# A change to a kernel

A Trainium2 kernel in Tile for eight cores. Each change is traced through the code before it is run; then its result is given, and at the end why.

## The inputs

From the reference program:

~~~python
kernel_name = 'mk_decoder_postln_d1_seqx_r4_56c701'
~~~

The reference program's inputs, by name, type and shape, before any split over the cores:

~~~text
x: bfloat16 [1, 2048, 256]
ctx_1024: bfloat16 [1, 1601, 256]
L0_attn_Wq: bfloat16 [64, 256]
L0_attn_Wk: bfloat16 [64, 256]
L0_attn_Wv: bfloat16 [64, 256]
L0_attn_Wo: bfloat16 [256, 64]
L0_xattn_Wq: bfloat16 [256, 1024]
L0_xattn_Wkv: bfloat16 [256, 2048]
L0_xattn_Wout: bfloat16 [1024, 256]
L0_xattn_bout: bfloat16 [256]
L0_ffn_w1_w: bfloat16 [1024, 256]
L0_ffn_w1_s: bfloat16 [1024]
L0_ffn_w2_w: bfloat16 [1024, 256]
L0_ffn_w2_s: bfloat16 [1024]
L0_ffn_h1_w: bfloat16 [1024, 1024]
L0_ffn_h1_s: bfloat16 [1024]
L0_ffn_h2_w: bfloat16 [1024, 1024]
L0_ffn_h2_s: bfloat16 [1024]
L0_ffn_w3_w: bfloat16 [256, 1024]
L0_ffn_w3_s: bfloat16 [256]
~~~

## The kernel

This version passes the check below.

~~~python
import numpy as np
import concourse.bass as bass
import concourse.tile as tile
from concourse import mybir
from concourse.expressions import smin
from concourse.libnrt import ArmIdentity, get_dma_mask_from_physical
BF = mybir.dt.bfloat16
F32 = mybir.dt.float32
AF = mybir.ActivationFunctionType
OP = mybir.AluOpType
ET = mybir.EngineType
AX = ("core_a", "core_b", "hbm")
NCTX = 1601
D = 256
H = 1024
ROWS = 256
CORES = 128
def _bf16(v):
    b = (int(np.float32(v).view(np.uint32)) + 0x8000) & 0xFFFF0000
    return float(np.uint32(b).view(np.float32))
EDEN = (_bf16(1e-6), _bf16(1e-6 - _bf16(1e-6)))
def input_shard_spec():
    return {"x": (None, AX, None), "L0_xattn_Wkv": (AX, None)}
def _table():
    t = np.zeros((8, 16), np.float32)
    for r in range(8):
        t[r, 0:8] = np.arange(8) < r
        t[r, 8] = -float(256 * r - min(256 * r, NCTX - 256))
        t[r, 9] = float(NCTX - 256 * r)
    return t
def kernel(tc, ins, outs):
    nc = tc.nc
    out = outs[0]
    x, ctx = ins["x"], ins["ctx_1024"]
    wq, wk, wv, wo = (ins["L0_attn_W" + c] for c in "qkvo")
    xwkv, xwout, xbout = ins["L0_xattn_Wkv"], ins["L0_xattn_Wout"], ins["L0_xattn_bout"]
    w1, w2, h1, h2, w3 = (ins["L0_ffn_%s_w" % n] for n in ("w1", "w2", "h1", "h2", "w3"))
    s1, s2, sh1, sh2, s3 = (ins["L0_ffn_%s_s" % n] for n in ("w1", "w2", "h1", "h2", "w3"))
    dep_sync = mybir.DependencyInfo(mybir.DependencyClass.Sync, mybir.DependencyReason.DATA)
    table = nc.inline_tensor(_table(), name="rank_table")
    with (
        tc.sbuf_pool(name="sb", bufs=1) as sb,
        tc.psum_pool(name="ps", bufs=1) as pp,
        tc.manual_schedule(engines={ET.PE, ET.Activation, ET.DVE, ET.Pool, ET.SP}),
    ):
        def bank(i, name, dt=F32):
            return pp.tile([128, 512 if dt == F32 else 1024], dt, name=name, tag="b%d" % i, bufs=1)
        def T(shape, dt, name, **kw):
            return sb.tile(shape, dt, name=name, **kw)
        def transpose(dst, src, n=128):
            nc.tensor.transpose(dst, src, ident[:, 0:n])
        dif = T([128, 2, ROWS], F32, "dif")
        nc.gpsimd.iota(dif[:], pattern=[[-128, 2], [1, ROWS]], base=0, channel_multiplier=-1,
                       allow_small_or_imprecise_dtypes=True)
        xo = T([128, 2, D], BF, "xo")
        nc.sync.dma_start(out=xo[:], in_=x[0].rearrange("(j p) d -> p j d", p=128))
        wn = T([128, 3, D], BF, "wn")
        for i, w in enumerate((wk, wv, wq)):
            nc.sync.dma_start(out=wn[0:64, i, :], in_=w[:, :])
        xwv = T([32, H], BF, "xwv")
        nc.gpsimd.dma_start(out=xwv[:], in_=xwkv[:, H : 2 * H])
        xwo = T([128, 8, D], BF, "xwo")
        def load_xwo(eng, a, b):
            eng.dma_start(out=xwo[:, a:b, :], in_=xwout[a * 128 : b * 128, :].rearrange("(b p) d -> p b d", p=128))
        load_xwo(nc.gpsimd, 0, 2)
        load_xwo(nc.gpsimd, 2, 4)
        load_xwo(nc.sync, 4, 8)
        won = T([128, 2, 128], BF, "won")
        nc.sync.dma_start(out=won[:, :, 0:64], in_=wo[:, :].rearrange("(j p) k -> p j k", p=128))
        win = [T([128, 8, D], BF, "win%d" % i) for i in range(2)]
        def load_win(i, a, b):
            return nc.sync.dma_start(out=win[i][:, a:b, :], in_=(w1, w2)[i][a * 128 : b * 128, :].rearrange(
                "(b p) d -> p b d", p=128))
        load_win(0, 0, 2)
        load_win(1, 0, 2)
        zt = T([128, 512], BF, "zt")
        nc.vector.memset(zt[:], 0.0)
        eps = T([128, 1], F32, "eps")
        nc.vector.memset(eps[:], 1e-5)
        junk = T([128, 1], F32, "junk")
        nc.scalar.activation(junk[:], eps[:], AF.Exp)
        pid = nc.scalar.partition_id()
        tab = T([128, 16], F32, "tab")
        nc.scalar.dma_start(out=tab[:], in_=table[bass.ds(pid, 1), :].to_broadcast([128, 16]))
        ctxa = T([128, 2, D], BF, "ctxa")
        nc.vector.memset(wn[64:128], 0.0)
        ident = T([128, 128], BF, "ident")
        nc.vector.tensor_scalar(ident[:], dif[:, 0, 0:128], 0.0, None, op0=OP.is_equal)
        kf = T([128, 2, 128], BF, "kf")
        nc.vector.memset(kf[:, :, 64:128], 0.0)
        vo = T([128, 2, 65], BF, "vo")
        nc.vector.memset(vo[:, :, 64:65], 1.0)
        c128 = T([128, 128], BF, "c128")
        nc.vector.memset(c128[:], 1.0 / 128)
        ones = T([128, 128], BF, "ones")
        nc.vector.memset(ones[:], 1.0)
        nc.vector.memset(won[:, :, 64:128], 0.0)
        xwvT = T([128, 384], BF, "xwvT")
        nc.vector.memset(xwvT[:, 256:384], 0.0)
        qT = T([128, ROWS], BF, "qT")
        nc.vector.memset(qT[64:128, :], 0.0)
        imask = T([128, 8, 128], BF, "imask")
        nc.vector.memset(imask[:], 0.0)
        ex = T([128, 8, 66], BF, "ex")
        nc.vector.memset(ex[64:128, :, :], 0.0)
        bo = T([128, D], BF, "bo")
        nc.vector.memset(bo[:], 0.0)
        scn = T([128, 128], BF, "scn")
        nc.vector.memset(scn[:], 0.0)
        woT = T([65, D + 1], BF, "woT")
        eden = T([128, D + 1], BF, "eden")
        tri = T([128, 128], BF, "tri")
        mhalf = T([128, 1], F32, "mhalf")
        nc.gpsimd.memset(mhalf[:], -0.5)
        nc.sync.dma_start(out=bo[0:1, :], in_=xbout[None, :])
        exc = T([128, 8, 2], BF, "exc")
        M = T([128, 2, D], BF, "M")
        every = [T([128, 8, D], BF, "every%d" % j) for j in range(2)]
        pw = bank(7, "pw")
        def warm(n, cols=128):
            for _ in range(n):
                nc.tensor.matmul(pw[:, 0:cols], zt[:, 0:128], zt[:, 0:cols], start=True, stop=True)
        with tc.collective(
            replica_groups=[list(range(8))], shared_outs=[ex[:], exc[:], M[:]], sems=3
        ) as cc:
            warm(4, 512)
            warm(1)
            xoT = T([128, 2, ROWS], BF, "xoT")
            wT = T([128, 3, 2, 64], BF, "wT")
            px_ = [bank(k, "px_%d" % k, BF) for k in range(2)]
            pwT = [bank(2 + i, "pwT%d" % i, BF) for i in range(3)]
            def wtrans(i):
                for k in range(2):
                    transpose(pwT[i][:, k * 64 : k * 64 + 64], wn[:, i, k * 128 : k * 128 + 128], 64)
                nc.scalar.copy(wT[:, i].rearrange("p k c -> p (k c)"), pwT[i][:, 0:128])
            for k in range(2):
                for j in range(2):
                    transpose(px_[k][:, j * 128 : j * 128 + 128], xo[:, j, k * 128 : k * 128 + 128])
                nc.vector.tensor_copy(xoT[:, k, :], px_[k][:, 0:256])
            wtrans(0)
            nc.scalar.dma_start(out=ctxa[:], in_=ctx[0, bass.ds(smin(pid * 256, NCTX - 256), 256), :].rearrange(
                "(j p) d -> p j d", p=128))
            warm(2, 176)
            wtrans(1)
            pk, pv = bank(5, "pk"), bank(6, "pv")
            for j in range(2):
                o = pk[:, j * 64 : j * 64 + 64]
                nc.tensor.matmul(o, c128[:], ones[:, 0:64], start=True, stop=False)
                for k in range(2):
                    nc.tensor.matmul(o, xoT[:, k, j * 128 : j * 128 + 128], wT[:, 0, k, :],
                                     start=False, stop=(k == 1))
            warm(1, 160)
            ke = T([128, 128], F32, "ke")
            nc.scalar.activation(ke[:], pk[:, 0:128], AF.Exp, bias=-1.0)
            for j in range(2):
                for k in range(2):
                    nc.tensor.matmul(pv[:, j * 64 : j * 64 + 64], xoT[:, k, j * 128 : j * 128 + 128],
                                     wT[:, 1, k, :], start=(k == 0), stop=(k == 1))
            nc.vector.memset(eden[:], 0.0)
            nc.vector.memset(eden[0:2, D : D + 1], EDEN[1])
            nc.vector.memset(eden[0:1, D : D + 1], EDEN[0])
            nc.vector.memset(woT[:], 0.0)
            nc.vector.memset(woT[64:65, D : D + 1], 1.0)
            nc.scalar.copy(vo[:, :, 0:64], pv[:, 0:128].rearrange("p (j c) -> p j c", j=2))
            nc.vector.scalar_tensor_tensor(kf[:, :, 0:64], ke[:].rearrange("p (j c) -> p j c", j=2), 1.0,
                                           pk[:, 0:128].rearrange("p (j c) -> p j c", j=2),
                                           op0=OP.min, op1=OP.max)
            wtrans(2)
            pxw = bank(3, "pxw", BF)
            for ib in range(8):
                nc.tensor.transpose(pxw[:, ib * 32 : ib * 32 + 32], xwv[:, ib * 128 : ib * 128 + 128],
                                    ident[0:32, 0:32])
            nc.scalar.copy(xwvT[:, 0:256], pxw[:, 0:256])
            pS = bank(2, "pS")
            for j in range(2):
                nc.tensor.matmul(pS[:, 0:65], kf[:, j, :], vo[:, j, :], start=(j == 0), stop=(j == 1))
            rm = T([128, 2], BF, "rm")
            nc.vector.tensor_scalar(rm[:], dif[:, :, 0], tab[:, 8:9], None, op0=OP.is_le)
            pay = T([64, 66], BF, "pay")
            nc.gpsimd.memset(pay[:], 0.0)
            paid = nc.vector.tensor_copy(pay[:, 0:65], pS[0:64, 0:65])
            nc.vector.tensor_scalar(tri[:], dif[:, 0, 0:128], 0.0, None, op0=OP.is_ge)
            sel = T([128, 2, ROWS], BF, "sel")
            nc.vector.tensor_scalar(sel[:], dif[:], tab[:, 8:9], None, op0=OP.is_equal)
            nc.gpsimd.tensor_tensor(imask[:, :, 0:64], ident[:, 0:64].unsqueeze(1).to_broadcast([128, 8, 64]),
                                    tab[:, 0:8].unsqueeze(2).to_broadcast([128, 8, 64]), op=OP.mult)
            cc.remote_dma_broadcast_einops(ex[0:64], pay[:], remote_sem=cc.sems[0], repeat="R p f -> S p R f")
            cc.wait_inc(cc.sems[0], 16, acquire=[ex[:]])
            def behind(load, inst):
                tc.add_manual_dep(load.ins, inst.ins.name, dep_sync, reason="the send goes first")
            pM = bank(3, "pM")
            def m_rows(bs):
                for ib in bs:
                    nc.tensor.matmul(pM[:, 0:256], xwvT[:, ib * 32 : ib * 32 + 128], xwo[:, ib, :],
                                     start=(ib == 0), stop=(ib == 7))
            pq = [bank(j, "pq%d" % j) for j in range(2)]
            qe = [T([64, 128], F32, "qe%d" % j) for j in range(2)]
            for j in range(2):
                o = pq[j][0:64, 0:128]
                nc.tensor.matmul(o, c128[:, 0:64], ones[:], start=True, stop=False)
                for k in range(2):
                    nc.tensor.matmul(o, wT[:, 2, k, :], xoT[:, k, j * 128 : j * 128 + 128],
                                     start=False, stop=(k == 1))
                nc.scalar.activation(qe[j][:], pq[j][0:64, 0:128], AF.Exp, bias=-1.0)
            nc.scalar.activation(junk[:], eps[:], AF.Sqrt)
            m_rows(range(0, 8))
            pkT = bank(4, "pkT", BF)
            for j in range(2):
                transpose(pkT[:, j * 128 : j * 128 + 128], kf[:, j, :])
            kT = T([128, ROWS], BF, "kT")
            for j in range(2):
                nc.vector.scalar_tensor_tensor(qT[0:64, j * 128 : j * 128 + 128], qe[j][:], 1.0,
                                               pq[j][0:64, 0:128], op0=OP.min, op1=OP.max)
            nc.vector.tensor_copy(kT[:], pkT[:, 0:256])
            mine = T([32, D], BF, "mine")
            mined = nc.vector.tensor_copy(mine[:], pM[0:32, 0:256])
            cc.remote_dma_broadcast_einops(M[:], mine[:], remote_sem=cc.sems[2],
                                           repeat="R (q b) d -> S (R q) b d", sizes={"b": 2})
            cc.wait_inc(cc.sems[2], 16, acquire=[M[:]])
            for i in range(2):
                behind(load_win(i, 2, 4), mined)
            for i, w in enumerate((s1, s2, sh1, sh2)):
                nc.sync.dma_start(out=scn[8 * i : 8 * i + 8, :], in_=w.rearrange("(b p) -> b p", p=128))
            cperm = ctxa[:].rearrange("p j (c b) -> p j b c", b=2)
            pc = bank(1, "pc")
            ctxT = T([128, 2, 2, ROWS], BF, "ctxT")
            def pc_mm(b):
                for j in range(2):
                    nc.tensor.matmul(pc[:, b * 256 : b * 256 + 256], cperm[:, j, b], sel[:, j, :],
                                     start=(j == 0), stop=(j == 1))
            psum_c = bank(6, "psum_c")
            for b in range(2):
                for j in range(2):
                    nc.tensor.matmul(psum_c[:, b : b + 1], cperm[:, j, b], rm[:, j : j + 1],
                                     start=(j == 0), stop=(j == 1))
            payc = T([128, 2], BF, "payc")
            nc.vector.tensor_copy(payc[:], psum_c[:, 0:2])
            cc.remote_dma_broadcast_einops(exc[:], payc[:], remote_sem=cc.sems[1], repeat="R p f -> S p R f")
            cc.wait_inc(cc.sems[1], 16, acquire=[exc[:]])
            thr = T([128, 1], F32, "thr")
            nc.vector.tensor_tensor(thr[:], tab[:, 9:10], dif[:, 0, 0:1], op=OP.add)
            late = T([128, ROWS], BF, "late")
            nc.gpsimd.tensor_scalar(late[:], dif[:, 0, :], thr[:], None, op0=OP.is_ge)
            pwo = bank(2, "pwo", BF)
            for j in range(2):
                transpose(pwo[:, j * 128 : j * 128 + 128], won[:, j, :])
            nc.vector.tensor_copy(woT[0:64, 0:D], pwo[0:64, 0:D])
            pa0, pa1 = bank(5, "pa0"), bank(0, "pa1")
            aT = T([128, 3, 128], BF, "aT")
            nc.tensor.matmul(pa0[:, 0:128], kT[:, 0:128], qT[:, 0:128], start=True, stop=True)
            nc.tensor.matmul(pa1[:, 0:128], kT[:, 0:128], qT[:, 128:256], start=True, stop=True)
            nc.tensor.matmul(pa1[:, 128:256], kT[:, 128:256], qT[:, 128:256], start=True, stop=True)
            nc.vector.tensor_tensor(aT[:, 0, :], pa0[:, 0:128], tri[:], op=OP.mult)
            pP = bank(4, "pP")
            for r in range(8):
                nc.tensor.matmul(pP[:, 0:65], imask[:, r, :], ex[:, r, 0:65], start=(r == 0), stop=(r == 7))
            S = T([128, 65], BF, "S")
            nc.vector.tensor_copy(S[:], pP[:, 0:65])
            nc.vector.tensor_copy(aT[:, 1, :], pa1[:, 0:128])
            nc.vector.tensor_tensor(aT[:, 2, :], pa1[:, 128:256], tri[:], op=OP.mult)
            pc_mm(0)
            pc_mm(1)
            nc.scalar.copy(ctxT[:, 0], pc[:, 0:512].rearrange("p (b s) -> p b s", b=2))
            banks_w = {(0, 0): 2, (1, 0): 1, (0, 1): 6, (1, 1): 5, (0, 2): 2, (1, 2): 1, (0, 3): 6, (1, 3): 5}
            w1T = T([128, 2, H], BF, "w1T")
            w2T = T([128, 2, H], BF, "w2T")
            def glu_weights(i, q, out_dve=False, by=nc.vector.tensor_copy):
                p = bank(banks_w[i, q], "pww", BF)
                for k in range(2):
                    for o in range(2):
                        transpose(p[:, k * 256 + o * 128 : k * 256 + o * 128 + 128],
                                  win[i][:, 2 * q + o, k * 128 : k * 128 + 128])
                args = (w1T, w2T)[i][:, :, q * 256 : q * 256 + 256], p[:, 0:512].rearrange("p (k o) -> p k o", k=2)
                if out_dve:
                    return lambda: by(*args)
                nc.scalar.copy(*args)
            pn = [bank((6, 5)[j], "pn%d" % j) for j in range(2)]
            po = [bank((4, 0)[j], "po%d" % j) for j in range(2)]
            def eden_mm(j):
                nc.tensor.matmul(po[j][:, 0 : D + 1], ones[:], eden[:], start=True, stop=False)
            nc.tensor.matmul(pn[0][0:65, 0:128], S[:], qT[:, 0:128], start=True, stop=False)
            nc.tensor.matmul(pn[0][0:65, 0:128], vo[:, 0, :], aT[:, 0, :], start=False, stop=True)
            eden_mm(0)
            glu_weights(0, 0)
            nc.tensor.matmul(pn[1][0:65, 0:128], S[:], qT[:, 128:256], start=True, stop=False)
            for t in range(2):
                nc.tensor.matmul(pn[1][0:65, 0:128], vo[:, t, :], aT[:, 1 + t, :], start=False, stop=(t == 1))
            meanT = T([128, 2], F32, "meanT")
            nT = [T([65, 128], BF, "nT%d" % j) for j in range(2)]
            eden_mm(1)
            for j in range(2):
                nc.vector.tensor_copy(nT[j][:], pn[j][0:65, 0:128])
                if j == 0:
                    nc.vector.tensor_reduce(meanT[:], exc[:].rearrange("p r c -> p c r"),
                                            axis=mybir.AxisListType.X, op=OP.add)
                nc.tensor.matmul(po[j][:, 0 : D + 1], nT[j][:], woT[:], start=False, stop=True)
        s3b = T([128, D], BF, "s3b")
        nc.sync.dma_start(out=s3b[:], in_=s3[None, :].to_broadcast([128, D]))
        h1T = T([128, 8, H], BF, "h1T")
        h2T = T([128, 8, H], BF, "h2T")
        w3T = T([128, 8, D], BF, "w3T")
        for w, wT_, a, b in ((w1, w1T, 512, 768), (w2, w2T, 512, 768), (w1, w1T, 768, 1024), (w2, w2T, 768, 1024),
                             (h1, h1T, 0, 256), (h1, h1T, 256, 512), (h1, h1T, 512, 1024),
                             (h2, h2T, 0, 512), (h2, h2T, 512, 1024)):
            nc.sync.dma_start_transpose(out=wT_[:, :, a:b], in_=w[a:b, :])
        nc.sync.dma_start_transpose(out=w3T[:], in_=w3[:, :])
        def mean_rows():
            for b in range(2):
                nc.gpsimd.tensor_scalar(ctxT[:, 1, b, :], late[:], meanT[:, b : b + 1], 1.0 / NCTX,
                                        op0=OP.mult, op1=OP.mult)
        x1 = [T([128, D], F32, "x1_%d" % j) for j in range(2)]
        z = [T([128, D], F32, "z%d" % j) for j in range(2)]
        x2 = T([128, 2, D], BF, "x2")
        x2T = T([128, 2, ROWS], BF, "x2T")
        e1, rs, sg, sg2, cv, v, g, av, mw = ([T([128, 1], F32, "%s%d" % (n, j)) for j in range(2)] for n in (
            "e1", "rs", "sg1", "sg2", "cv", "v", "g", "av", "mw"))
        mv, st = {}, {}
        def bn_st(src, tag):
            st[tag] = T([128, 6], F32, tag + "st")
            nc.vector.bn_stats(st[tag][:], src)
        def bn_ag(tag):
            mv[tag] = T([128, 2], F32, tag + "mv")
            nc.vector.bn_aggr(mv[tag][:], st[tag][:])
            return mv[tag][:, 1:2]
        def bn(src, tag, between=None):
            bn_st(src, tag)
            if between:
                between()
            return bn_ag(tag)
        def rsqrt_pool(dst, var, add):
            nc.vector.tensor_scalar(dst[:], var, add, None, op0=OP.add)
            nc.gpsimd.tensor_tensor(dst[:], dst[:], mhalf[:], op=OP.pow)
        def x1_(j):
            nc.vector.scalar_tensor_tensor(x1[j][:], xo[:, j, :], po[j][:, D : D + 1], po[j][:, 0:D],
                                           op0=OP.mult, op1=OP.add)
        def e1_(j):
            nc.scalar.activation(e1[j][:], po[j][:, D : D + 1], AF.Square, scale=float(np.sqrt(1e-5)))
        def px_stats(j):
            bn_st(px[j][:, 0:256], "p%d" % j)
            bn_ag("p%d" % j)
            nc.vector.tensor_scalar(g[j][:], mv["p%d" % j][:, 1:2], 1e-5, None, op0=OP.add)
        def sigma(j):
            nc.scalar.activation(sg[j][:], mv["a%d" % j][:, 1:2], AF.Sqrt, bias=e1[j][:])
            nc.scalar.activation(sg2[j][:], sg[j][:], AF.Copy, scale=2.0 / D)
        def cov(j):
            a = mv["a%d" % j]
            nc.vector.tensor_tensor(v[j][:], a[:, 1:2], e1[j][:], op=OP.add)
            nc.vector.scalar_tensor_tensor(z[j][:], x1[j][:], a[:, 0:1], px[j][:, 0:256], op0=OP.subtract,
                                           op1=OP.mult, accum_out=cv[j][:])
            nc.vector.scalar_tensor_tensor(av[j][:], v[j][:], g[j][:], a[:, 1:2], op0=OP.mult, op1=OP.add)
        def sigma2(j):
            nc.scalar.activation(rs[j][:], cv[j][:], AF.Sqrt, scale=sg2[j][:], bias=av[j][:])
            nc.scalar.activation(mw[j][:], mv["p%d" % j][:, 0:1], AF.Identity, scale=sg[j][:],
                                 bias=mv["a%d" % j][:, 0:1])
        def x2_(j):
            nc.vector.scalar_tensor_tensor(z[j][:], px[j][:, 0:256], sg[j][:], x1[j][:], op0=OP.mult, op1=OP.add)
            nc.vector.reciprocal(rs[j][:], rs[j][:])
            nc.vector.tensor_scalar(x2[:, j, :], z[j][:], mw[j][:], rs[j][:], op0=OP.subtract, op1=OP.mult)
        def x2T_(j, b, act):
            js = slice(j * 128, j * 128 + 128)
            pt = bank(b, "pt%d" % j, BF)
            for k in range(2):
                transpose(pt[:, k * 128 : k * 128 + 128], x2[:, j, k * 128 : k * 128 + 128])
            (nc.scalar.copy if act else nc.vector.tensor_copy)(x2T[:, :, js], pt[:, 0:256].rearrange("p (k s) -> p k s", k=2))
        px = [bank(3, "px0"), bank(4, "px1")]
        def px_mm(j, h):
            if h == 0:
                nc.tensor.matmul(px[j][:, 0:256], ones[:], bo[:], start=True, stop=False)
            for b in range(2):
                nc.tensor.matmul(px[j][:, 0:256], ctxT[:, h, b, j * 128 : j * 128 + 128], M[:, b, :],
                                 start=False, stop=(h == 1 and b == 1))
        mean_rows()
        px_mm(0, 0)
        px_mm(0, 1)
        px_stats(0)
        x1_(0)
        e1_(0)
        bn(x1[0][:], "a0")
        sigma(0)
        px_mm(1, 0)
        px_mm(1, 1)
        glu_weights(1, 0)
        cov(0)
        sigma2(0)
        glu_weights(0, 1)
        glu_weights(1, 1)
        psc = bank(2, "psc", BF)
        transpose(psc[:, 0:32], scn[:], 32)
        sc = T([128, 32], F32, "sc")
        nc.scalar.copy(sc[:], psc[:, 0:32])
        x2_(0)
        warm(6, 256)
        x2T_(0, 3, True)
        x1_(1)
        e1_(1)
        bn(x1[1][:], "a1")
        sigma(1)
        px_stats(1)
        cov(1)
        sigma2(1)
        nc.scalar.activation(junk[:], eps[:], AF.Silu)
        x2_(1)
        order = [0, 4, 2, 1, 6, 5, 3, 7]
        def nb():
            order.append(order.pop(0))
            return order[-1]
        ha = T([128, 8, ROWS], BF, "ha")
        hb = T([128, 8, ROWS], BF, "hb")
        hc = T([128, 8, ROWS], BF, "hc")
        def glu_mm(os, s, between=None):
            ps = [bank(nb(), "pg%d" % i) for i in range(2)]
            at = {o: slice(n * 128, n * 128 + 128) for n, o in enumerate(os)}
            for o in os:
                if between and o == os[-2]:
                    between()
                for p, wT_ in zip(ps, (w1T, w2T)):
                    for k in range(2):
                        nc.tensor.matmul(p[:, at[o]], wT_[:, k, o * 128 : o * 128 + 128],
                                         x2T[:, k, s], start=(k == 0), stop=(k == 1))
            def finish():
                for o in os:
                    sg = T([128, 128], F32, "sg", tag="sg", bufs=8)
                    nc.scalar.activation(sg[:], ps[0][:, at[o]], AF.Silu, scale=sc[:, o : o + 1])
                    nc.vector.scalar_tensor_tensor(ha[:, o, s], ps[1][:, at[o]], sc[:, 8 + o : 9 + o], sg[:],
                                                   op0=OP.mult, op1=OP.mult)
            return finish
        def hidden_mm(ph, wT_, src, o, s):
            for k in range(8):
                nc.tensor.matmul(ph, wT_[:, k, o * 128 : o * 128 + 128], src[:, k, s], start=(k == 0), stop=(k == 7))
        def hidden_out(ph, dst, so, o, s):
            nc.scalar.activation(dst[:, o, s], ph, AF.Gelu, scale=sc[:, so + o : so + o + 1])
        def hidden(wT_, src, dst, so, os, s):
            for o in os:
                ph = bank(nb(), "ph")[:, 0 : s.stop - s.start]
                hidden_mm(ph, wT_, src, o, s)
                hidden_out(ph, dst, so, o, s)
        def last(cc, j):
            py = bank(nb(), "py")[:, 0:256]
            nc.tensor.matmul(py, ident[:], x2[:, j, :], start=True, stop=False)
            for k in range(8):
                nc.tensor.matmul(py, hc[:, k, j * 128 : j * 128 + 128], w3T[:, k, :], start=False, stop=(k == 7))
            r3 = T([128, 1], F32, "r3%d" % j)
            var = bn(py, "c%d" % j)
            if j:
                nc.scalar.activation(r3[:], var, AF.Sqrt, bias=eps[:])
                nc.vector.reciprocal(r3[:], r3[:])
            else:
                rsqrt_pool(r3, var, 1e-5)
            y = every[j][:, 0, :] if j else T([128, D], BF, "y")[:]
            nc.vector.tensor_scalar(y, py, mv["c%d" % j][:, 0:1], r3[:], op0=OP.subtract, op1=OP.mult)
            if j == 0:
                cc.remote_dma_broadcast_einops(every[j][:], y, remote_sem=cc.sems[j], repeat="R p f -> S p R f")
                cc.wait_inc(cc.sems[j], 16, acquire=[every[j][:]])
            else:
                nc.scalar.dma_start(out=out[0].rearrange("(r j p) d -> j p r d", r=8, p=128)[j][:, 0, :], in_=y)
                gather(cc, cc.sems[j], every[j])
            rows = out[0].rearrange("(r j p) d -> j p r d", r=8, p=128)[j]
            if j == 0:
                nc.sync.dma_start(out=rows, in_=every[j][:])
            else:
                nc.sync.dma_start(out=rows[:, 1:8, :], in_=every[j][:, 1:8, :])
        def gather(cc, sem, dst):
            where = {ArmIdentity(k, n=CORES).logical: ArmIdentity(k, n=CORES).pa for k in range(CORES)}
            for arm in tc.SwitchCoreId([ET.Pool], n=CORES):
                rank = arm.logical % 8
                root = where[arm.logical - rank]
                if rank == 0:
                    peers = [where[arm.logical + r] for r in range(1, 8)]
                    cc.wait_inc(sem, sum(get_dma_mask_from_physical(p.phys, root.phys).bit_count() for p in peers),
                                acquire=[dst[:]])
                else:
                    cc.remote_dma(dst[:, rank, :], dst[:, 0, :], remote_sem=sem, pid=root.pnc, routing_id=root.rid,
                                  dma_engine_mask=get_dma_mask_from_physical(arm.pa.phys, root.phys))
        half = [slice(0, 128), slice(128, 256)]
        g0 = [glu_mm(range(4), half[0]), glu_mm(range(4, 8), half[0], lambda: x2T_(1, 7, False))]
        for g in range(2):
            g0[g]()
            g0.append(glu_mm(range(4 * g, 4 * g + 4), half[1]))
        for g in range(2):
            g0[2 + g]()
        hidden(h1T, ha, hb, 16, range(8), half[0])
        hidden(h1T, ha, hb, 16, range(8), half[1])
        nc.vector.memset(every[1][:, 1:8, :], 0.0)
        nc.vector.tensor_tensor(w3T[:], w3T[:], s3b[:].unsqueeze(1).to_broadcast([128, 8, D]), op=OP.mult)
        with tc.collective(
            replica_groups=[list(range(8))], shared_outs=[every[0][:], every[1][:]], sems=2
        ) as cc:
            hidden(h2T, hb, hc, 24, range(8), half[0])
            last(cc, 0)
            hidden(h2T, hb, hc, 24, range(8), half[1])
            nc.scalar.activation(junk[:], eps[:], AF.Sqrt)
            last(cc, 1)
~~~

## The check

Each version is built for the chip and then run in the instruction-level simulator with its race detector on. The run must end, and the outputs must be finite and agree with the reference within bounds. A version can fail by a data race, a semaphore race, a deadlock, NaN or inf, wrong values, a read of memory that it has not written, or a refusal by the build. The simulator fills memory that was never written with NaN and refuses most reads of bytes that still belong to an earlier tile. Tile gives a tile its slot at its first write; tiles of one tag take their slots in the order in which the code first writes them, while other ready work may be reordered; a deadlock over slots is found when the kernel is built.

## Change 1, to the kernel above

~~~diff
--- before.py
+++ after.py
@@ -171,11 +171,15 @@
                 nc.tensor.transpose(pxw[:, ib * 32 : ib * 32 + 32], xwv[:, ib * 128 : ib * 128 + 128],
                                     ident[0:32, 0:32])
             nc.scalar.copy(xwvT[:, 0:256], pxw[:, 0:256])
+            def behind(load, inst):
+                tc.add_manual_dep(load.ins, inst.ins.name, dep_sync, reason="the send goes first")
             pS = bank(2, "pS")
             for j in range(2):
                 nc.tensor.matmul(pS[:, 0:65], kf[:, j, :], vo[:, j, :], start=(j == 0), stop=(j == 1))
             rm = T([128, 2], BF, "rm")
             nc.vector.tensor_scalar(rm[:], dif[:, :, 0], tab[:, 8:9], None, op0=OP.is_le)
+            thr = T([128, 1], F32, "thr")
+            nc.vector.tensor_tensor(thr[:], tab[:, 9:10], dif[:, 0, 0:1], op=OP.add)
             pay = T([64, 66], BF, "pay")
             nc.gpsimd.memset(pay[:], 0.0)
             paid = nc.vector.tensor_copy(pay[:, 0:65], pS[0:64, 0:65])
@@ -186,8 +190,13 @@
                                     tab[:, 0:8].unsqueeze(2).to_broadcast([128, 8, 64]), op=OP.mult)
             cc.remote_dma_broadcast_einops(ex[0:64], pay[:], remote_sem=cc.sems[0], repeat="R p f -> S p R f")
             cc.wait_inc(cc.sems[0], 16, acquire=[ex[:]])
-            def behind(load, inst):
-                tc.add_manual_dep(load.ins, inst.ins.name, dep_sync, reason="the send goes first")
+            behind(load_win(0, 2, 4), paid)
+            load_win(1, 2, 4)
+            load_win(0, 4, 8)
+            for i, w in enumerate((s1, s2, sh1, sh2)):
+                nc.sync.dma_start(out=scn[8 * i : 8 * i + 8, :], in_=w.rearrange("(b p) -> b p", p=128))
+            late = T([128, ROWS], BF, "late")
+            nc.gpsimd.tensor_scalar(late[:], dif[:, 0, :], thr[:], None, op0=OP.is_ge)
             pM = bank(3, "pM")
             def m_rows(bs):
                 for ib in bs:
@@ -203,59 +212,55 @@
                                      start=False, stop=(k == 1))
                 nc.scalar.activation(qe[j][:], pq[j][0:64, 0:128], AF.Exp, bias=-1.0)
             nc.scalar.activation(junk[:], eps[:], AF.Sqrt)
-            m_rows(range(0, 8))
             pkT = bank(4, "pkT", BF)
             for j in range(2):
                 transpose(pkT[:, j * 128 : j * 128 + 128], kf[:, j, :])
+            cperm = ctxa[:].rearrange("p j (c b) -> p j b c", b=2)
+            m_rows(range(0, 4))
+            psum_c = bank(6, "psum_c")
+            for b in range(2):
+                for j in range(2):
+                    nc.tensor.matmul(psum_c[:, b : b + 1], cperm[:, j, b], rm[:, j : j + 1],
+                                     start=(j == 0), stop=(j == 1))
+            m_rows(range(4, 8))
             kT = T([128, ROWS], BF, "kT")
             for j in range(2):
                 nc.vector.scalar_tensor_tensor(qT[0:64, j * 128 : j * 128 + 128], qe[j][:], 1.0,
                                                pq[j][0:64, 0:128], op0=OP.min, op1=OP.max)
             nc.vector.tensor_copy(kT[:], pkT[:, 0:256])
+            payc = T([128, 2], BF, "payc")
+            nc.vector.tensor_copy(payc[:], psum_c[:, 0:2])
+            cc.remote_dma_broadcast_einops(exc[:], payc[:], remote_sem=cc.sems[1], repeat="R p f -> S p R f")
+            cc.wait_inc(cc.sems[1], 16, acquire=[exc[:]])
             mine = T([32, D], BF, "mine")
             mined = nc.vector.tensor_copy(mine[:], pM[0:32, 0:256])
             cc.remote_dma_broadcast_einops(M[:], mine[:], remote_sem=cc.sems[2],
                                            repeat="R (q b) d -> S (R q) b d", sizes={"b": 2})
             cc.wait_inc(cc.sems[2], 16, acquire=[M[:]])
-            for i in range(2):
-                behind(load_win(i, 2, 4), mined)
-            for i, w in enumerate((s1, s2, sh1, sh2)):
-                nc.sync.dma_start(out=scn[8 * i : 8 * i + 8, :], in_=w.rearrange("(b p) -> b p", p=128))
-            cperm = ctxa[:].rearrange("p j (c b) -> p j b c", b=2)
+            behind(load_win(1, 4, 8), mined)
             pc = bank(1, "pc")
             ctxT = T([128, 2, 2, ROWS], BF, "ctxT")
             def pc_mm(b):
                 for j in range(2):
                     nc.tensor.matmul(pc[:, b * 256 : b * 256 + 256], cperm[:, j, b], sel[:, j, :],
                                      start=(j == 0), stop=(j == 1))
-            psum_c = bank(6, "psum_c")
-            for b in range(2):
-                for j in range(2):
-                    nc.tensor.matmul(psum_c[:, b : b + 1], cperm[:, j, b], rm[:, j : j + 1],
-                                     start=(j == 0), stop=(j == 1))
-            payc = T([128, 2], BF, "payc")
-            nc.vector.tensor_copy(payc[:], psum_c[:, 0:2])
-            cc.remote_dma_broadcast_einops(exc[:], payc[:], remote_sem=cc.sems[1], repeat="R p f -> S p R f")
-            cc.wait_inc(cc.sems[1], 16, acquire=[exc[:]])
-            thr = T([128, 1], F32, "thr")
-            nc.vector.tensor_tensor(thr[:], tab[:, 9:10], dif[:, 0, 0:1], op=OP.add)
-            late = T([128, ROWS], BF, "late")
-            nc.gpsimd.tensor_scalar(late[:], dif[:, 0, :], thr[:], None, op0=OP.is_ge)
-            pwo = bank(2, "pwo", BF)
-            for j in range(2):
-                transpose(pwo[:, j * 128 : j * 128 + 128], won[:, j, :])
-            nc.vector.tensor_copy(woT[0:64, 0:D], pwo[0:64, 0:D])
             pa0, pa1 = bank(5, "pa0"), bank(0, "pa1")
             aT = T([128, 3, 128], BF, "aT")
             nc.tensor.matmul(pa0[:, 0:128], kT[:, 0:128], qT[:, 0:128], start=True, stop=True)
             nc.tensor.matmul(pa1[:, 0:128], kT[:, 0:128], qT[:, 128:256], start=True, stop=True)
             nc.tensor.matmul(pa1[:, 128:256], kT[:, 128:256], qT[:, 128:256], start=True, stop=True)
+            pwo = bank(2, "pwo", BF)
+            for j in range(2):
+                transpose(pwo[:, j * 128 : j * 128 + 128], won[:, j, :])
+            nc.vector.tensor_copy(woT[0:64, 0:D], pwo[0:64, 0:D])
             nc.vector.tensor_tensor(aT[:, 0, :], pa0[:, 0:128], tri[:], op=OP.mult)
             pP = bank(4, "pP")
             for r in range(8):
                 nc.tensor.matmul(pP[:, 0:65], imask[:, r, :], ex[:, r, 0:65], start=(r == 0), stop=(r == 7))
             S = T([128, 65], BF, "S")
             nc.vector.tensor_copy(S[:], pP[:, 0:65])
+            meanT = T([128, 2], F32, "meanT")
+            nc.vector.tensor_reduce(meanT[:], exc[:].rearrange("p r c -> p c r"), axis=mybir.AxisListType.X, op=OP.add)
             nc.vector.tensor_copy(aT[:, 1, :], pa1[:, 0:128])
             nc.vector.tensor_tensor(aT[:, 2, :], pa1[:, 128:256], tri[:], op=OP.mult)
             pc_mm(0)
@@ -285,25 +290,20 @@
             nc.tensor.matmul(pn[1][0:65, 0:128], S[:], qT[:, 128:256], start=True, stop=False)
             for t in range(2):
                 nc.tensor.matmul(pn[1][0:65, 0:128], vo[:, t, :], aT[:, 1 + t, :], start=False, stop=(t == 1))
-            meanT = T([128, 2], F32, "meanT")
             nT = [T([65, 128], BF, "nT%d" % j) for j in range(2)]
             eden_mm(1)
             for j in range(2):
                 nc.vector.tensor_copy(nT[j][:], pn[j][0:65, 0:128])
-                if j == 0:
-                    nc.vector.tensor_reduce(meanT[:], exc[:].rearrange("p r c -> p c r"),
-                                            axis=mybir.AxisListType.X, op=OP.add)
                 nc.tensor.matmul(po[j][:, 0 : D + 1], nT[j][:], woT[:], start=False, stop=True)
-        s3b = T([128, D], BF, "s3b")
-        nc.sync.dma_start(out=s3b[:], in_=s3[None, :].to_broadcast([128, D]))
         h1T = T([128, 8, H], BF, "h1T")
         h2T = T([128, 8, H], BF, "h2T")
         w3T = T([128, 8, D], BF, "w3T")
-        for w, wT_, a, b in ((w1, w1T, 512, 768), (w2, w2T, 512, 768), (w1, w1T, 768, 1024), (w2, w2T, 768, 1024),
-                             (h1, h1T, 0, 256), (h1, h1T, 256, 512), (h1, h1T, 512, 1024),
+        for w, wT_, a, b in ((h1, h1T, 0, 256), (h1, h1T, 256, 512), (h1, h1T, 512, 1024),
                              (h2, h2T, 0, 512), (h2, h2T, 512, 1024)):
             nc.sync.dma_start_transpose(out=wT_[:, :, a:b], in_=w[a:b, :])
         nc.sync.dma_start_transpose(out=w3T[:], in_=w3[:, :])
+        s3b = T([128, D], BF, "s3b")
+        nc.sync.dma_start(out=s3b[:], in_=s3[None, :].to_broadcast([128, D]))
         def mean_rows():
             for b in range(2):
                 nc.gpsimd.tensor_scalar(ctxT[:, 1, b, :], late[:], meanT[:, b : b + 1], 1.0 / NCTX,
@@ -335,23 +335,20 @@
                                            op0=OP.mult, op1=OP.add)
         def e1_(j):
             nc.scalar.activation(e1[j][:], po[j][:, D : D + 1], AF.Square, scale=float(np.sqrt(1e-5)))
-        def px_stats(j):
-            bn_st(px[j][:, 0:256], "p%d" % j)
-            bn_ag("p%d" % j)
-            nc.vector.tensor_scalar(g[j][:], mv["p%d" % j][:, 1:2], 1e-5, None, op0=OP.add)
         def sigma(j):
             nc.scalar.activation(sg[j][:], mv["a%d" % j][:, 1:2], AF.Sqrt, bias=e1[j][:])
             nc.scalar.activation(sg2[j][:], sg[j][:], AF.Copy, scale=2.0 / D)
         def cov(j):
             a = mv["a%d" % j]
+            nc.vector.tensor_scalar(g[j][:], mv["p%d" % j][:, 1:2], 1e-5, None, op0=OP.add)
             nc.vector.tensor_tensor(v[j][:], a[:, 1:2], e1[j][:], op=OP.add)
             nc.vector.scalar_tensor_tensor(z[j][:], x1[j][:], a[:, 0:1], px[j][:, 0:256], op0=OP.subtract,
                                            op1=OP.mult, accum_out=cv[j][:])
             nc.vector.scalar_tensor_tensor(av[j][:], v[j][:], g[j][:], a[:, 1:2], op0=OP.mult, op1=OP.add)
         def sigma2(j):
-            nc.scalar.activation(rs[j][:], cv[j][:], AF.Sqrt, scale=sg2[j][:], bias=av[j][:])
             nc.scalar.activation(mw[j][:], mv["p%d" % j][:, 0:1], AF.Identity, scale=sg[j][:],
                                  bias=mv["a%d" % j][:, 0:1])
+            nc.scalar.activation(rs[j][:], cv[j][:], AF.Sqrt, scale=sg2[j][:], bias=av[j][:])
         def x2_(j):
             nc.vector.scalar_tensor_tensor(z[j][:], px[j][:, 0:256], sg[j][:], x1[j][:], op0=OP.mult, op1=OP.add)
             nc.vector.reciprocal(rs[j][:], rs[j][:])
@@ -369,37 +366,48 @@
             for b in range(2):
                 nc.tensor.matmul(px[j][:, 0:256], ctxT[:, h, b, j * 128 : j * 128 + 128], M[:, b, :],
                                  start=False, stop=(h == 1 and b == 1))
+        def stats(j):
+            bn_st(px[j][:, 0:256], "p%d" % j)
+            bn_st(x1[j][:], "a%d" % j)
+            bn_ag("p%d" % j)
+            bn_ag("a%d" % j)
         mean_rows()
         px_mm(0, 0)
         px_mm(0, 1)
-        px_stats(0)
         x1_(0)
         e1_(0)
-        bn(x1[0][:], "a0")
+        stats(0)
+        glu_weights(1, 0)
         sigma(0)
+        glu_weights(0, 1)
         px_mm(1, 0)
         px_mm(1, 1)
-        glu_weights(1, 0)
         cov(0)
         sigma2(0)
-        glu_weights(0, 1)
         glu_weights(1, 1)
         psc = bank(2, "psc", BF)
         transpose(psc[:, 0:32], scn[:], 32)
         sc = T([128, 32], F32, "sc")
+        x2_(0)
+        out02 = glu_weights(0, 2, True, nc.scalar.copy)
+        out12 = glu_weights(1, 2, True, nc.scalar.copy)
+        out03 = glu_weights(0, 3, True, nc.scalar.copy)
+        out13 = glu_weights(1, 3, True, nc.vector.tensor_copy)
+        warm(2, 256)
+        x2T_(0, 3, True)
         nc.scalar.copy(sc[:], psc[:, 0:32])
-        x2_(0)
-        warm(6, 256)
-        x2T_(0, 3, True)
+        out02()
         x1_(1)
         e1_(1)
-        bn(x1[1][:], "a1")
+        stats(1)
         sigma(1)
-        px_stats(1)
+        out12()
         cov(1)
         sigma2(1)
         nc.scalar.activation(junk[:], eps[:], AF.Silu)
+        out03()
         x2_(1)
+        out13()
         order = [0, 4, 2, 1, 6, 5, 3, 7]
         def nb():
             order.append(order.pop(0))
~~~

### Trace

1. The hunks in order.
 - Hunk 1: `behind` is defined earlier; `thr` [128,1] moves up next to `rm` on DVE.
 - Hunk 2: win0 blocks 2-4 and 4-8, win1 blocks 2-4 and the four `scn` loads go after the first send, with only the first load tied to `paid`; `late` moves up on Pool.
 - Hunk 3: `m_rows` splits into 0-4 and 4-8 around `psum_c` (bank 6). `payc` and the `sems[1]` exchange precede the `sems[2]` one. win1 blocks 4-8 are tied to `mined`. `pwo` (bank 2) moves behind the `pa0`/`pa1` matmuls, and `meanT` moves behind `S`.
 - Hunk 4: the `meanT` reduce leaves the last loop. The four DMA transposes of w1/w2 rows 512-1024 go, and `s3b` moves after the transposes.
 - Hunk 5: `px_stats` becomes `stats`, `g` moves into `cov`, and `sigma2` swaps its two activations.
 - Hunk 6: the tail is reordered. Four deferred `glu_weights` are added (banks 2, 1, 6, 5), and `nc.scalar.copy(sc[:], psc[:, 0:32])` now stands after `x2T_(0, 3, True)`.

2. Hunk 1: is `thr` formed before its inputs? It reads `tab[:, 9:10]` and `dif[:, 0, 0:1]`. `tab` comes from the `nc.scalar.dma_start` near the top and `dif` from the `iota`. `late` on Pool reads `thr` and `dif`, both SBUF, so Pool touches no PSUM. `paid` and `load_win`'s return value exist before `behind(load_win(0, 2, 4), paid)`. Nothing is open here.

3. Do the loads cover every block that is later read? `glu_weights(i, q)` reads `win[i][:, 2 * q + o, ...]`: q=0 reads blocks 0,1; q=1 reads 2,3; q=2 reads 4,5; q=3 reads 6,7. win0 gets 0-2, 2-4, 4-8; win1 gets 0-2, 2-4, 4-8. Each output slice is `q * 256 : q * 256 + 256`, so four trips fill w1T and w2T columns 0-1023. The dropped DMA transposes wrote exactly 512-1024, now produced by q=2 and q=3. The written bytes are complete, provided the deferred copies run.

4. Hunk 3, bank 3 and bank 6: does `psum_c` between the halves of `m_rows` break the accumulation? `pM` is in bank 3, `psum_c` in bank 6. `start=(ib == 0)` fires once, in the first half, and `stop=(ib == 7)` is in the second. The Trainium skill's page on PSUM says a first matmul clears written bits only in its own 2 KiB bank, so the `psum_c` starts leave `pM` alone. The previous tenant of bank 6, `pv`, was last read by `nc.scalar.copy(vo[:, :, 0:64], ...)`, earlier in the code. `psum_c` columns b=0 and b=1 run one after the other: b=1's start clears bits, not data, after b=0 finished. That is harmless.

5. Do the exchanges stay matched? Three sends and three waits use sems 0, 1, 2, each with 16, each acquiring ex, exc, M. The order is now 0, 1, 2, the same on all cores. `payc` needs only `psum_c`, from `ctxa` and `rm`, neither of which comes from a later exchange. `meanT` reads `exc` after `cc.wait_inc(cc.sems[1], 16, acquire=[exc[:]])`; DVE waits there, but every core's send of `payc` stands earlier on DVE. No cycle arises.

6. `pwo` in bank 2: `pS` was last read by `paid`. `pa0` takes bank 5 after `pk`, read by `ke` and `kf`; `pa1` takes bank 0 after `pq0`, read by the `qT` line for j=0. `pP` takes bank 4 after `pkT`, read by the `kT` copy. `woT[0:64, 0:D]` is written before `nT @ woT`. All of these readers precede the next writer in code order.

7. Hunk 5: `stats(j)` reads `px[j]` (bank 3 or 4) and `x1[j]`; `x1_(j)` comes first at both calls. `cov` forms `g` from `mv["p%d"]`, set in `stats`. `sigma2` reads `sg`, `sg2`, `av`, `cv`, all written before. `px1` in bank 4 follows `po[0]`, whose readers `x1_(0)` and `e1_(0)` precede `px_mm(1, 0)`. The swap of the two activations changes no value.

8. Hunk 6, bank by bank. Does each deferred tile find its bank free? `glu_weights(1, 2)` takes bank 1 after `(1, 0)`, copied at once by ACT. `(0, 3)` takes bank 6 after `(0, 1)` and `(1, 3)` takes bank 5 after `(1, 1)`, both copied at once. `(0, 2)` takes bank 2. Its previous tenant is `psc = bank(2, "psc", BF)`, with tag "b2" and `bufs=1`. The only reader of `psc` is `nc.scalar.copy(sc[:], psc[:, 0:32])`, which now comes later than the transposes of `(0, 2)`.

9. Can that reader run while PE waits? The per-engine order in the code, with `tc.manual_schedule` naming PE, Activation, DVE, Pool and SP, is as follows.
 - PE: `transpose(psc[:, 0:32], scn[:], 32)`; four transposes of `(0, 2)` into bank 2; four each into banks 1, 6, 5; `warm(2, 256)`; two transposes of `x2T_(0, 3, True)` into `pt0`, bank 3.
 - ACT: copy of `(1, 1)`; copy of `pt0` into `x2T` (act is True); copy of `psc` into `sc`; `out02`.
 PE's first transpose of `(0, 2)` needs the slot of `psc`, so it waits for the `sc` copy. The `sc` copy stands behind the `pt0` copy on ACT. The `pt0` copy needs the `pt0` transposes, which stand behind `(0, 2)` on PE. The circle is closed: `(0, 2)` waits for `sc`, `sc` for the `pt0` copy, the `pt0` copy for PE, and PE for `(0, 2)`.

10. Could something open the circle? The Trainium skill's pages on PSUM and TensorE state that ScalarE's queue is strict FIFO and that TensorE matmuls start in program order, with only weight loads pulled ahead, so the hardware does not reorder either side. A free scheduler could emit the ready `sc` copy early. The block, however, lists both engines in `manual_schedule`, which by its name fixes the code order; its body is not printed. The `junk` activations placed ahead of some table-set changes fit such a fixed order. A second slot for bank 2 does not exist: `bufs=1`.

11. The remaining places. `out02` would read its tile after `sc`, and `out13` runs on DVE after `x2_(1)`. `glu_mm` takes banks 0, 4 and then 2, 1, whose tenants `out02` and `out12` are done by then; w1T/w2T columns 512-1023 are written by four copies before the matmuls of `range(4, 8)`. `x2T_(0, 3, ...)` enters bank 3 after `x2_(0)`, the last reader of `px0`. None adds another fault.

12. Weighing: loads, exchanges, accumulations and statistics close. The one fault is the `sc` copy placed behind a copy that depends on PE work queued after bank 2's next tenant. In fixed engine order it holds on every schedule and should be met as a slot deadlock at build time. The remaining doubt is whether the scheduler would lift the `sc` copy forward. The forecast is a deadlock.

Verdict before the run: it deadlocks (chance of passing: 10 in 100).

### Result

The version deadlocked.

~~~text
concourse.bass_interp.DeadlockException: Deadlock detected!
Tile pww_450 (needed by I-451, InstMatmult from kernel.py::51) is waiting for a slot of tag 'b2' of pool 'ps' (bufs=1); all of that tag's slots are held by psc_444.
If the tiles on a line above must be live at the same time, raise bufs= for their tag or give some of them another tag.
Core 0, ins I-452, InstMatmult from kernel.py::51 deadlocked waiting for instruction I-451, InstMatmult from kernel.py::51 to start in instruction I-452
Core 0, ins I-453, InstMatmult from kernel.py::51 deadlocked waiting for instruction I-452, InstMatmult from kernel.py::51 to start in instruction I-453
~~~

## Trying a fix

Step 9 of the trace found this fault. In the message, `pww_450` is the tile of `(0, 2)`, I-451 its first transpose, and `psc_444` the holder of `b2`; I-452 and I-453 merely queue behind. The `sc` copy must precede the `pt0` copy on ACT.

~~~diff
--- before.py
+++ after.py
@@ -389,4 +389,5 @@
         transpose(psc[:, 0:32], scn[:], 32)
         sc = T([128, 32], F32, "sc")
+        nc.scalar.copy(sc[:], psc[:, 0:32])
         x2_(0)
         out02 = glu_weights(0, 2, True, nc.scalar.copy)
@@ -396,5 +397,4 @@
         warm(2, 256)
         x2T_(0, 3, True)
-        nc.scalar.copy(sc[:], psc[:, 0:32])
         out02()
         x1_(1)
~~~

The `sc` copy now needs only the `psc` transpose, which PE issues before `(0, 2)`, so bank 2 is freed without any later PE work. The deferred tiles in banks 2, 1, 6 and 5 are each copied before `glu_mm` claims those banks. The copy adds no tile and no space. What remains is a second fault hidden by the build stop, in the reordered loads or exchanges; the recount of banks and engine orders shows none. Chance of passing: 90 in 100.

The patched version passed the check.

The run confirms that freeing bank 2 before the `pt0` copy removes the deadlock; the patched version was not run on a chip. The patch cures the fault and gives up one placement: ACT does the `sc` copy ahead of the `pt0` copy again. "must precede" in the cause is too strong: by the code, placing `x2T_(0, 3, True)` ahead of the transposes of `(0, 2)` on PE would also open the circle with the `sc` copy left behind the `pt0` copy; that order was not run. The other hunks passed together; none was tested alone.

## Why change 1 failed

The rule comes from the code and the message: tag `b2` has `bufs=1`, so the next tile of that tag gets the slot only after the old tile's last reader. That reader may not depend on work queued behind the next tile's first write.

In the starting kernel the same `psc` lines were safe: the `sc` copy followed the transpose at once, and no later tile took bank 2 before it.

On a chip. The build stops while the instructions are being ordered, so no program exists and nothing reaches a chip.

The trace in hindsight. Steps 8 and 9 decided it: step 8 found the reader of `psc` placed after the `(0, 2)` transposes, and step 9 closed the circle through the `pt0` copy on ACT. The message confirms the waiting tile, the holder and the tag; the ACT side of the circle is read from the code.

Step 5 is false in "every core's send of `payc` stands earlier on DVE": what stands on DVE is the `tensor_copy` into `payc`; the send is `cc.remote_dma_broadcast_einops`. Its conclusion is unaffected.

Step 10 rested on the unprinted body of `manual_schedule`. The result settles that the `sc` copy was not lifted forward. The patched version, which keeps the other moves of change 1, bears out that no second fault trips the check there.

To carry over. When a change delays the last read of a tile whose tag has a single slot, find the next tile of that tag and the engine that first writes it. Check that nothing queued behind that first write on its engine is needed by the delayed read, or by anything queued ahead of that read on its own engine.
